# A change to a kernel

A Trainium2 kernel in raw Bass. Each change is traced through the code before it is run; then its result is given, and at the end why.

## The inputs

From the reference program:

~~~python
kernel_name = 'mk_seq_postln_d1_jaxref_r4_8d1ddb'
~~~

The reference program's inputs, by name, type and shape:

~~~text
L0_attn_x: float32 [4, 1024, 512]
L0_attn_Wq: float32 [512, 1024]
L0_attn_Wk: float32 [512, 256]
L0_attn_Wv: float32 [512, 256]
L0_attn_Wo: float32 [1024, 512]
L0_attn_lambda_q1: float32 [32]
L0_attn_lambda_k1: float32 [32]
L0_attn_lambda_q2: float32 [32]
L0_attn_lambda_k2: float32 [32]
L0_attn_gn_w: float32 [1024]
L0_attn_gn_b: float32 [1024]
L0_ffn_W_up: float32 [2048, 512]
L0_ffn_W_gate: float32 [2048, 512]
L0_ffn_W_down: float32 [512, 2048]
~~~

## The kernel

This version passes the check below. Parts that the changes do not touch are left out, as marked.

~~~python
import math
from collections import namedtuple
from contextlib import ExitStack
import numpy as np
import concourse.bass as bass
from concourse import mybir
F32, F32R, F16, BF16 = mybir.dt.float32, mybir.dt.float32r, mybir.dt.float16, mybir.dt.bfloat16
F8, I32 = mybir.dt.float8e4, mybir.dt.int32
ACT = mybir.ActivationFunctionType
ALU = mybir.AluOpType
AX = mybir.AxisListType
B, T, D = 4, 1024, 512
H, KV, DH = 16, 4, 32
E = 2048
P = 128
NT = T // P
DC = D // P
EB = E // P
BANK = 512
# ... lines 20 to 29 left out
NH = B * H * NT
DUOS = NH // 2
CHUNKS = NH // 16
STEP = namedtuple("STEP", "b c t r duo")
T_ORDER = (7, 0, 6, 1, 5, 2, 4, 3)
def step_of(n):
    chunk, at = divmod(n, 16)
    return STEP(chunk // 8, chunk % 8, T_ORDER[at // 4 * 2 + at % 2], at // 2 % 2, 2 * (n // 4) + n % 2)
STEPS = [step_of(n) for n in range(NH)]
def heads_of(duo):
    n = 4 * (duo // 2) + duo % 2
    return n, n + 2
def turns(n):
    return STEPS[n].t // 4 + 1
# ... lines 44 to 49 left out
SCORE_AFTER = {}
# ... lines 51 to 62 left out
PIECES = {"xT": 1, "E": 2, "O": 2, "V": 2, "wo": 4, "x1T": 1, "up": 1, "gate": 1, "y": 2}
COST = {"xT": 0.44, "E": 1.72, "O": 1.72, "V": 1.72, "wo": 1.72, "x1T": 0.44, "up": 1.73, "gate": 1.73, "y": 1.73}
PROJECT_BY = 390
# ... lines 66 to 71 stand in the diff
        x = [JOB("xT", b, h, p, j) for j in range(4)]
        if units[0] == "v":
# ... lines 74 to 97 left out
PROJECTION = projection_jobs()
MIXING = [j for _b in range(B) for j in mixing_jobs(_b)]
OF_KIND = {_kind: [j for j in PROJECTION + MIXING if j.kind == _kind] for _kind in PIECES}
V_JOBS, O_JOBS, X_JOBS = OF_KIND["V"], OF_KIND["O"], OF_KIND["xT"]
ROT = {j: i for i, j in enumerate(O_JOBS)}
# ... lines 103 to 108 left out
LN_JOBS = [j for j in MIXING if j.kind == "wo" or j.kind == "y" and j.i == 1]
# ... lines 110 to 115 left out
def y_last(b):
    return JOB("y", b, 1, 1, 3)
# ... lines 118 to 138 stand in the diff
        return 0.29 + 0.00083 * width(a)
    if what == "evict":
        return 0.11 + 0.107 * blocks_of(a, b)
    if what == "minimum":
        return 0.15 + 0.00105 * width(a)
# ... lines 144 to 160 stand in the diff
    if what == "scores":
        g, duo = a // 32, STEPS[a].duo
        out = [ITEM("load q", duo), ITEM("load k", g)]
        held = SCORE_AFTER[2 * a + b]
        if held:
# ... lines 166 to 175 stand in the diff
        out = [ITEM("moments", a)]
    elif what == "variance":
# ... lines 178 to 181 left out
        kind = a.kind
# ... lines 183 to 185 left out
        elif kind in "EO":
# ... lines 187 to 193 left out
        elif kind in ("up", "gate"):
# ... lines 195 to 197 left out
    elif what == "evict":
        out = [ITEM("turn", a, b)]
        back = a - (6 if a % 2 else 4)
        if back >= 0:
            out.append(ITEM("values", STEPS[back].duo))
# ... lines 203 to 209 stand in the diff
            out.append(ITEM("store v", V_JOBS[VJ[a] - 1]))
        if a.kind == "up":
# ... lines 212 to 216 left out
    elif what == "sum":
        out = [ITEM("load weight", a, 0)]
    elif what == "load x":
# ... lines 220 to 230 stand in the diff
        out = [ITEM("lambda sums")]
    elif what == "minus lambda":
# ... lines 233 to 239 left out
    elif what == "combine":
        out = [ITEM("factor", a)]
    elif what == "empty":
# ... lines 243 to 253 stand in the diff
            out.append(ITEM("copy", a))
        if a in LN and LN[a] >= 4:
# ... lines 256 to 271 stand in the diff
        out = [ITEM("sum", PREP - 1)]
    elif what == "scales":
        out = [ITEM("totals")]
    elif what == "constants":
        out = [ITEM("scales")]
    elif what == "ternary":
# ... lines 278 to 285 stand in the diff
        out = [ITEM("empty", a)]
    elif what == "rotate":
        out = [ITEM("empty", a)]
    elif what == "low":
# ... lines 290 to 295 stand in the diff
        out = [ITEM("copy", a)]
    elif what == "load q":
        b0, c, t, _, _ = STEPS[heads_of(a)[0]]
        out = [stored(b0, t // 4, 2 + c // 2)]
# ... lines 300 to 312 stand in the diff
            out.append(ITEM("fill", JOB("wo", (a - 2) // 8, 0, (a - 2) % 8, 0), 3))
    elif what == "load wo":
# ... lines 315 to 327 left out
def stored(b, h, u):
    return ITEM("store rotated", O_JOBS[ROT_OF[b, h, u]])
# ... lines 330 to 332 left out
STRINGS = {
    "pe": [[ITEM("scores", n, m) for n, m in _maps], [ITEM("turn", n, h) for n, h in _halves],
# ... lines 335 to 341 stand in the diff
            [ITEM("load x", i) for i in range(len(X_JOBS) - X_FIRST)], [ITEM("load w", i) for i in range(len(WLOADS))]],
    "dve": [[ITEM("minimum", n, m) for n, m in _maps],
# ... lines 344 to 356 stand in the diff
           [ITEM("store a", c) for c in range(CHUNKS)], [ITEM("load a", i) for i in range(B * NT)],
           [ITEM("store out", j) for j in OF_KIND["y"] if j.i == 1],
           [ITEM("load wo", b, c) for b in range(B - 1) for c in range(8)], [ITEM("load wo", B - 1, c) for c in range(8)],
           [ITEM("load x1", b, k) for b in range(B) for k in range(4)], [ITEM("load weight", i) for i in range(2 * PREP)]],
}
# ... lines 362 to 376 stand in the diff
    current = None
    small = None
# ... lines 379 to 381 left out
    for job in reversed(PROJECTION):
# ... lines 383 to 390 left out
        if item in ready_of:
            return ready_of[item]
        r = 0.0
        for other in after(item):
# ... lines 395 to 402 left out
    def next_fill(now):
        nonlocal at_128
        if current is not None:
            item = ITEM("fill", *current)
# ... lines 407 to 413 left out
        if ip < len(PROJECTION):
# ... lines 415 to 418 left out
            item = ITEM("fill", PROJECTION[ip], 0)
# ... lines 420 to 422 left out
        if im < len(MIXING):
            item = ITEM("fill", MIXING[im], 0)
# ... lines 425 to 430 left out
        r, _, item = min((c for c in choice if c[0] <= soon + 0.5), key=lambda c: c[1])
        return r, item
    def choose(e):
        now = free[e]
        heads = []
        for s, string in enumerate(STRINGS[e]):
            if at[e][s] < len(string):
                item = string[at[e][s]]
# ... lines 439 to 446 left out
                if any(other not in end for other in others):
                    continue
# ... lines 449 to 454 stand in the diff
                        continue
                    r = max(r, bank_free[m])
# ... lines 457 to 469 left out
    while True:
# ... lines 471 to 474 left out
        start, e, (_, _, item, s) = min(picks, key=lambda p: p[0])
        what, a, b = item
        done = start + takes(item)
        free[e] = done
        end[item] = done + (LANDS[what] if what in LANDS else HAND_OVER[e])
        order[e].append(item)
        if s is not None:
# ... lines 482 to 487 stand in the diff
            bank_uses[m] += 1
            bank_free[m] = None
        elif what == "evict":
            bank_free[where[ITEM("turn", a, b)][0]] = end[item]
        elif what == "fill":
# ... lines 493 to 502 left out
            current = (a, b + 1) if b + 1 < PIECES[a.kind] else None
        elif what == "copy" and a.kind in ("xT", "V") or what == "empty":
# ... lines 505 to 512 stand in the diff
    out_tiles = out.rearrange("b (t p) d -> b t p d", p=P)
# ... lines 514 to 520 left out
    with ctx:
        def sb(name, shape, dt=F32):
            return ctx.enter_context(nc.sbuf_tensor(name, shape, dt))
        def sem(name):
            return ctx.enter_context(nc.semaphore(name))
# ... lines 526 to 528 left out
        ident = sb("ident", [P, P])
# ... lines 530 to 542 left out
        cs = sb("cs", [P, 2, T])
        t4 = sb("t4", [P, 4, BANK])
        hl = sb("hl", [P, 4, BANK])
# ... lines 546 to 548 left out
        vkv = sb("vkv", [P, 2, NT, 64])
# ... lines 550 to 555 left out
        linv = sb("linv", [P, 8, 2])
# ... lines 557 to 564 stand in the diff
        gsm = sb("gsm", [P, 8])
# ... lines 566 to 572 left out
        x1 = sb("x1", [P, NT, D])
# ... lines 574 to 589 left out
        S = [ctx.enter_context(nc.psum_tensor(f"S{m}", [P, 2, BANK], F32)) for m in range(2)]
        F = [ctx.enter_context(nc.psum_tensor(f"F{m}", [P, BANK], F32)) for m in range(3)]
        PV = ctx.enter_context(nc.psum_tensor("PV", [P, BANK], F32))
# ... lines 593 to 600 left out
        s_wo_late = sem("s_wo_late")
# ... lines 602 to 608 stand in the diff
        s_rast = [sem(f"s_rast{k}") for k in range(2)]
# ... lines 610 to 625 left out
        s_rot = sem("s_rot")
        s_hi = sem("s_hi")
        s_lo = sem("s_lo")
# ... lines 629 to 635 left out
        s_score = sem("s_score")
# ... lines 637 to 639 left out
        s_comb = sem("s_comb")
# ... lines 641 to 646 stand in the diff
        s_gm = sem("s_gm")
# ... lines 648 to 652 left out
        def freed(eng, job):
            bank, use = BANK_OF[job]
            eng.wait_ge(s_ffree[bank], use + 1)
# ... lines 656 to 661 stand in the diff
            if t >= 4:
# ... lines 663 to 670 left out
        def dt_of(n):
            return dt_short[:, n // 2 % 3, :, :] if n % 2 else dt_long[:, n // 2 % 2, :, :]
# ... lines 673 to 676 left out
        def _(sp):
            def store_rotated(job):
                u = ROT[job]
                dst = dk[job.b] if job.j == 0 else dq[job.b, job.j - 2]
                sp.wait_ge(s_lo, u + 1)
                sp.dma_start(dst[:, :, :, job.h * BANK:(job.h + 1) * BANK].rearrange("a (e i) m t -> (i m) (a e) t", e=2),
                             hl[:, :, :]).then_inc(s_hlst, 16)
            def store_v(job):
                freed(sp, job)
                t = 4 * job.h + 2 * job.j
                sp.dma_start(dv[job.b, t:t + 2].rearrange("t p d -> p t d"), v_home(VJ[job])).then_inc(s_vst, 16)
            def load_q(duo):
                n = heads_of(duo)[0]
                b, c, t, _, _ = STEPS[n]
                sp.wait_ge(s_hlst, 16 * (ROT_OF[b, t // 4, 2 + c // 2] + 1))
                if duo >= 4:
                    sp.wait_ge(s_score, 2 * heads_of(duo - 4)[1] + 2)
                at = 4 * (c % 2)
                src = dq[b, c // 2, :, :, at:at + 4, t * P:(t + 1) * P].rearrange("a d m t -> (a d) m t")
                for half in range(2):
                    sp.dma_start(qstk[64 * half:64 * half + 64, duo % 4, :, :], src).then_inc(s_qin[duo % 4], 16)
# ... lines 698 to 705 stand in the diff
            def load_v(g):
                b, kv = divmod(g, KV)
                sp.wait_ge(s_vst, 16 * 4 * (b + 1))
                if g >= 2:
                    sp.wait_ge(s_pv, 16 * (g - 1))
                sp.dma_start(vkv[:, g % 2, :, :], dv[b, :, :, 64 * kv:64 * kv + 64].rearrange("t p d -> p t d"))\
                    .then_inc(s_vin[g % 2], 16)
            def store_attention(chunk):
                sp.wait_ge(s_norm, chunk + 1)
                sp.dma_start(da[chunk // 8, chunk % 8], ra[:, chunk % 2, :]).then_inc(s_rast[chunk % 2], 16)
            def load_a(i):
                b, k = divmod(i, NT)
                if k == 0:
                    for slot in range(2):
                        sp.wait_ge(s_rast[slot], 16 * 4 * (b + 1))
                if i >= 2:
                    b2, k2 = divmod(i - 2, NT)
                    sp.wait_ge(s_ffull, INDEX[JOB("wo", b2, 0, k2, 0)] + 1)
# ... lines 724 to 784 left out
            for half in range(2):
                sp.wait_ge(s_out[half], 16 * 4 * B)
        @block.tensor
        def _(pe):
            def turn(n, half):
                bank, use = BANK_OF[ITEM("turn", n, half)]
                if half == 0:
                    pe.wait_ge(s_comb, n + 1)
                if use:
                    pe.wait_ge(s_ffree[bank], use)
                for k in range(min(4, STEPS[n].t + 1 - 4 * half)):
# ... lines 796 to 801 stand in the diff
                if r == 0 and m == 0:
                    pe.wait_ge(s_qin[duo % 4], 32 * (duo // 4 + 1))
# ... lines 804 to 809 left out
                for h in range(parts):
                    last = nc.tensor.matmul(slot[:, h, :], qstk[:, duo % 4, 2 * r + m, :].bitcast(F32R),
                                            kstk[:, g % 2, m, h * w:(h + 1) * w].bitcast(F32R), start=True, stop=True)
                last.then_inc(s_score, 1)
            def values(duo):
                first, second = heads_of(duo)
# ... lines 816 to 820 left out
                turned(pe, second, turns(second) - 1)
                if duo:
# ... lines 823 to 833 stand in the diff
                last_piece = piece == PIECES[job.kind] - 1
                if piece == 0 and use:
                    pe.wait_ge(s_ffree[which], use)
                if job.kind == "xT":
# ... lines 838 to 844 left out
                    for c in range(DC):
                        last = nc.tensor.transpose(bank[:, c * P:(c + 1) * P], tile[:, c * P:(c + 1) * P], ident[:, :])
                elif job.kind in ("E", "O"):
# ... lines 848 to 850 left out
                    at = 0 if job.kind == "E" else P
                    for c in range(2 * piece, 2 * piece + 2):
                        last = nc.tensor.matmul(bank[:, :], wr[:, job.i % 2, c, at:at + P], xT[:, c, :],
                                                start=c == 0, stop=c == DC - 1)
                elif job.kind == "V":
# ... lines 856 to 858 left out
                    at = (2 * job.j + piece) * P
                    for c in range(DC):
                        last = nc.tensor.matmul(bank[:, piece * 256:(piece + 1) * 256], xT[:, c, at:at + P],
                                                wr[:, job.i % 2, c, :], start=c == 0, stop=c == DC - 1)
                elif job.kind == "wo":
# ... lines 864 to 871 left out
                    for c in range(2 * piece, 2 * piece + 2):
                        last = nc.tensor.matmul(bank[:, :], at_sb[:, i % 2, c, :], w[:, c, :], start=c == 0, stop=c == 7)
                elif job.kind == "x1T":
                    pe.wait_ge(s_ln, LN1[job.b, job.i] + 1)
                    for c in range(DC):
                        last = nc.tensor.transpose(bank[:, c * P:(c + 1) * P], x1[:, job.i, c * P:(c + 1) * P], ident[:, :])
                elif job.kind in ("up", "gate"):
# ... lines 879 to 883 left out
                    for c in range(DC):
                        for part in (x1_hi, x1_lo):
                            last = nc.tensor.matmul(bank[:, :], w[:, c, job.i * P:(job.i + 1) * P],
# ... lines 887 to 928 left out
        def _(act):
# ... lines 930 to 954 left out
            def copy(job):
# ... lines 956 to 978 left out
            def hidden_high(job):
                f = HID[job]
                freed(act, job)
                nc.scalar.activation(hid[:, 0, job.i % 8, :], th[:, f % NTH, :], ACT.Copy).then_inc(s_hhi, 1)
            for what, a, b in ORDER["act"]:
                if what == "exponent":
                    exponent(a, b)
# ... lines 986 to 995 stand in the diff
                    hidden_high(a)
                elif what == "normalise":
# ... lines 998 to 1003 left out
                    load_x(a)
# ... lines 1005 to 1011 stand in the diff
                    act.dma_start(gn_sb[:, :, :], gn).then_inc(s_gn, 16)
                elif what == "side":
# ... lines 1014 to 1030 left out
        def _(pool):
            done = [0]
            def link(ins):
# ... lines 1034 to 1039 stand in the diff
                ins.then_inc(s_const, 1)
                pool.wait_ge(s_const, made[0])
# ... lines 1042 to 1056 left out
            for what, a, b in ORDER["pool"]:
                if what == "factor":
                    duo = STEPS[a].duo
                    pool.wait_ge(s_exp, 2 * a + 2)
                    link(nc.gpsimd.tensor_tensor(linv[:, a % 8, :], lsum[:, a % 4, :], mone, ALU.pow))
# ... lines 1062 to 1073 stand in the diff
                elif what == "rsqrt":
                    i = LN[a]
                    pool.wait_ge(s_var, i + 1)
                    veps = lmv[:, i % 4, 1:2]
                    link(nc.gpsimd.tensor_scalar(veps, veps, LN_EPS, None, ALU.add))
                    link(nc.gpsimd.tensor_tensor(lrs[:, i % 4:i % 4 + 1], veps, mhalf, ALU.pow))
# ... lines 1080 to 1091 stand in the diff
                    link(nc.gpsimd.tensor_tensor(gsm[:, 4:5], gsm[:, 3:4], mhalf, ALU.pow))
# ... lines 1093 to 1098 stand in the diff
        def _(dve):
            chain = [0]
# ... lines 1101 to 1104 left out
            def neg_max(n, m):
# ... lines 1106 to 1112 left out
                if m == 0 and n >= 4:
                    dve.wait_ge(s_tb, TURN[n - 4, turns(n - 4) - 1] + 1)
                if m == 1 and n >= 2:
                    dve.wait_ge(s_comb, n - 1)
                dve.wait_ge(s_score, u + 1)
                nc.vector.tensor_tensor_reduce(out, slot, mask, -1.0, -NEG, ALU.add, ALU.min,
                                               nmax[:, u % 8:u % 8 + 1]).then_inc(s_negmax, 1)
            def high_part(u):
                dve.wait_ge(s_rot, u + 1)
                if u:
                    dve.wait_ge(s_hlst, 16 * u)
                nc.vector.tensor_scalar(hl[:, 0:2, :].bitcast(I32), t4[:, 0:2, :].bitcast(I32), HI_BITS, None,
                                        ALU.bitwise_and).then_inc(s_hi, 1)
# ... lines 1126 to 1133 left out
            def empty(job):
# ... lines 1135 to 1137 left out
                free = s_ffree[which]
                if job.kind in ("E", "O"):
# ... lines 1140 to 1160 stand in the diff
                    nc.vector.tensor_tensor(x1[:, job.i, :], bank[:, :], x1[:, job.i, :], ALU.add).then_inc(free, 1)
                    variance(job)
                elif job.kind == "x1T":
                    dve.wait_ge(s_xhi, X1T[job] + 1)
                    cols = slice(job.i * P, (job.i + 1) * P)
                    nc.vector.scalar_tensor_tensor(x1_lo[:, :, cols], bank[:, :].rearrange("p (c q) -> p c q", c=DC), XS,
                                                   x1_hi[:, :, cols], ALU.mult, ALU.subtract).then_inc(free, 1)
# ... lines 1168 to 1172 left out
                elif job.kind == "gate":
# ... lines 1174 to 1176 left out
                    nc.vector.scalar_tensor_tensor(th[:, f % NTH, :], th[:, f % NTH, :], 0.5 / (XS * XS * HS), bank[:, :],
                                                   ALU.mult, ALU.mult).then_inc(free, 1)
# ... lines 1179 to 1185 left out
            for what, a, b in ORDER["dve"]:
                if what == "minimum":
                    neg_max(a, b)
                elif what == "combine":
                    w = width(a)
                    dve.wait_ge(s_coef, a + 1)
                    nc.vector.scalar_tensor_tensor(e1_of(a)[:, 0:w], e2_of(a)[:, 0:w], coef[:, a % 2:a % 2 + 1],
# ... lines 1193 to 1206 stand in the diff
                    nc.vector.bn_stats(gst[:, 0, :], ra[:, a % 2, 0:BANK])
                    link(nc.vector.bn_stats(gst[:, 1, :], ra[:, a % 2, BANK:T]))
                    nc.vector.bn_aggr(gmv[:, :], gst[:, :, :].rearrange("p h s -> p (h s)")).then_inc(s_gmv, 1)
                elif what == "spread":
# ... lines 1211 to 1216 left out
                    nc.vector.tensor_tensor(gsm[:, 2:3], gsm[:, 1:2], gmv[:, 1:2], ALU.add).then_inc(s_rv, 1)
                elif what == "deviation":
                    dve.wait_ge(s_gv, a + 1)
                    nc.vector.tensor_scalar(gsm[:, 3:4], PV[:, 257:258], LN_EPS, None, ALU.add).then_inc(s_gve, 1)
                elif what == "lambda sums":
                    dve.wait_ge(s_lamin, 16)
                    link(nc.vector.tensor_tensor(lamp[:, :, :], lamv[:, :, 0, :], lamv[:, :, 1, :], ALU.mult))
                    nc.vector.tensor_reduce(lams, lamp[:, :, :], AX.X, ALU.add).then_inc(s_lam, 1)
                elif what == "minus lambda":
                    dve.wait_ge(s_lamexp, 1)
                    nc.vector.scalar_tensor_tensor(neglam[:, :], lame[:, 1:2], -LAMBDA_INIT, lame[:, 0:1],
                                                   ALU.add, ALU.subtract).then_inc(s_neglam, 1)
# ... lines 1229 to 1257 left out
def kernel(**inputs):
# ... lines 1259 to 1270 left out
    args = [nc.dram_tensor(n, a.shape, mybir.dt.from_np(a.dtype), kind="ExternalInput").ap() for n, a in arrays.items()]
    args.append(nc.dram_tensor("out", (B, T, D), F32, kind="ExternalOutput").ap())
# ... lines 1273 to 1275 left out
~~~

## The check

Each version is built for the chip and then run in the instruction-level simulator with its race detector on. The run must end, and the outputs must be finite and agree with the reference within bounds. A version can fail by a data race, a semaphore race, a deadlock, NaN or inf, wrong values, a read of memory that it has not written, or a refusal by the build. The simulator fills memory that was never written with NaN and refuses most reads of bytes that still belong to an earlier tile.

## Change 1, to the kernel above

~~~diff
--- before.py
+++ after.py
@@ -66,6 +66,7 @@
 ROT_FIRST = 4
 X_FIRST = 12
 PREP = 24
+KEYS_AT = 8
 def projection_jobs():
     out = []
     for p, (b, h, units) in enumerate(PASSES):
@@ -118,21 +119,23 @@
 ITEM = namedtuple("ITEM", "what a b", defaults=(0, 0))
 ABS_AT = [2 * i for i in range(PREP)]
 TERN_AT = [55 + 3 * i for i in range(PREP)]
-HAND_OVER = {"pe": 0.3, "act": 0.5, "dve": 0.2, "pool": 0.4}
+HAND_OVER = {"pe": .2, "act": .3, "dve": .2, "pool": .2}
 LANDS = {"load q": 3.1, "load k": 5.5, "load v": 4.5, "store v": 3.9, "store rotated": 5.2, "store a": 3.5, "load a": 4.4,
-         "store out": 2.5, "load wo": 4.0, "load x1": 6.0, "load weight": 4.5, "load x": 3.7, "load w": 4.2, "load rope": 6.0, "load lambda": 5.0, "load first": 2.5}
+         "store out": 2.5, "load wo": 4.0, "load x1": 6.0, "load weight": 4.5, "load x": 3.7, "load w": 4.2, "load rope": 5.0, "load lambda": 5.0, "load first": 2.5}
 def width(n):
     return (STEPS[n].t + 1) * P
 def blocks_of(n, half):
     return min(4, STEPS[n].t + 1 - 4 * half)
+def with_sums(n, half):
+    return STEPS[n].r == 1 and half == turns(n) - 1
 def takes(item):
     what, a, b = item
     if what == "scores":
         return 0.00043 * width(a) + 0.09
     if what == "turn":
-        return 0.109 * blocks_of(a, b) + 0.06
+        return 0.109 * (blocks_of(a, b) + with_sums(a, b)) + 0.06
     if what == "values":
-        return 0.22 * (STEPS[heads_of(a)[0]].t + 1) + 0.2
+        return 0.22 * (STEPS[heads_of(a)[0]].t + 1) + 0.1
     if what == "fill":
         return COST[a.kind] + 0.02
     if what == "exponent":
@@ -144,17 +147,16 @@
     if what == "combine":
         return 0.22 + 0.00102 * width(a)
     if what == "empty":
-        first = a.kind == "O" and ROT[a] < ROT_FIRST
-        return {"E": 1.25, "O": 5.2 if first else 1.25, "wo": 1.5, "x1T": 0.61, "up": 0.61, "gate": 0.61,
+        return {"E": 1.25, "O": 1.25, "wo": 1.5, "x1T": 0.61, "up": 0.61, "gate": 0.61,
                 "y": 1.55 if a.i else 0.67}[a.kind]
     if what == "factor":
         return 1.45 if STEPS[a].r else 1.15
     return {"mean": 0.2, "variance": 0.2, "totals": 0.2, "inverses": 0.2, "copy": 0.55, "hidden": 0.55, "sum": 1.1,
-            "lambda": 0.3, "normalise": 0.65, "high": 0.63, "product": 0.22, "moments": 1.55,
+            "lambda": 0.3, "normalise": 0.65, "high": 0.63, "early": 3.1, "product": 0.22, "moments": 1.55,
             "spread": 0.5, "deviation": 0.16, "ternary": 1.25, "all sums": 0.3, "scales": 0.3, "constants": 0.7, "minus lambda": 0.2,
             "load q": 1.0, "load k": 1.9, "load first": 0.5, "load x1": 0.5, "load wo": 0.48, "load a": 0.5, "store v": 0.45,
             "store rotated": 0.45, "store a": 0.45, "store out": 0.5, "load weight": 0.5, "load v": 0.5, "load lambda": 0.8, "lambda sums": 0.5,
-            "hidden low": 1.32, "rsqrt": 1.5, "rotate": 2.9, "low": 2.6, "group": 2.9, "side": 1.1}.get(what, 0.06)
+            "hidden low": 1.32, "rsqrt": 1.5, "rotate": 1.35, "low": 1.3, "group": 1.5, "settle": 1.25, "side": 1.1}.get(what, 0.06)
 def after(item):
     what, a, b = item
     out = []
@@ -166,10 +168,11 @@
             out.append(ITEM("minimum", *divmod(held - 1, 2)))
     elif what == "turn":
         out = [ITEM("combine", a)]
+        if with_sums(a, b) and STEPS[a].duo >= 2:
+            out.append(ITEM("inverses", STEPS[a].duo - 2))
     elif what == "values":
         first, second = heads_of(a)
-        out = [ITEM("load v", a // 16), ITEM("evict", first, turns(first) - 1), ITEM("evict", second, turns(second) - 1),
-               ITEM("factor", second)]
+        out = [ITEM("load v", a // 16), ITEM("evict", first, turns(first) - 1), ITEM("evict", second, turns(second) - 1)]
         if a:
             out.append(ITEM("product", a - 1))
     elif what == "mean":
@@ -203,7 +206,8 @@
     elif what == "exponent":
         out = [ITEM("minimum", a, b)]
     elif what == "inverses":
-        out = [ITEM("values", a)] + [ITEM("product", a - 1)] * (a > 0)
+        second = heads_of(a)[1]
+        out = [ITEM("turn", second, turns(second) - 1)] + [ITEM("product", a - 2)] * (a >= 2)
     elif what == "copy":
         out = [ITEM("fill", a, PIECES[a.kind] - 1)]
         if a.kind == "V" and VJ[a] >= 3:
@@ -220,11 +224,11 @@
         out = [ITEM("fill", X_JOBS[X_FIRST + a - 2], 0)] if a >= 2 else []
     elif what == "load w":
         last = W_LAST[a - 2]
-        out = [ITEM("fill", last, PIECES[last.kind] - 1)] if a >= 2 else [ITEM("copy", X_JOBS[0])] * a
+        out = [ITEM("fill", last, PIECES[last.kind] - 1)] if a >= 2 else [ITEM("load rope", 0)] * a
     elif what == "load first":
         out = [ITEM("fill", X_JOBS[1], 0)] if a >= 4 else []
     elif what in ("load rope", "load lambda"):
-        out = [ITEM("copy", X_JOBS[1 if what == "load rope" else 3])]
+        out = [ITEM("copy", X_JOBS[2 * a if what == "load rope" else 3])]
     elif what == "lambda sums":
         out = [ITEM("load lambda")]
     elif what == "lambda":
@@ -243,11 +247,9 @@
         out = [ITEM("fill", a, PIECES[a.kind] - 1)]
         if a.kind == "E":
             u = ROT[JOB("O", a.b, a.h, a.i, a.j)]
-            out.append(ITEM("load rope"))
+            out.append(ITEM("load rope", a.h))
             if u:
-                out.append(ITEM("empty" if u <= ROT_FIRST else "low", O_JOBS[u - 1]))
-        elif a.kind == "O" and 0 < ROT[a] < ROT_FIRST:
-            out.append(ITEM("store rotated", O_JOBS[ROT[a] - 1]))
+                out.append(ITEM("early", O_JOBS[u - 1]) if u <= ROT_FIRST else ITEM("low", O_JOBS[u - 1], 1))
         elif a.kind == "wo":
             out.append(ITEM("load x1", a.b, a.i // 2))
         elif a.kind in ("x1T", "up"):
@@ -256,16 +258,18 @@
             out.append(ITEM("normalise", LN_JOBS[LN[a] - 4]))
     elif what == "normalise":
         out = [ITEM("rsqrt", a)]
+    elif what == "early":
+        out = [ITEM("empty", a)] + [ITEM("store rotated", O_JOBS[ROT[a] - 1])] * (ROT[a] > 0)
     elif what == "high":
-        out = [ITEM("rotate", a), ITEM("store rotated", O_JOBS[ROT[a] - 1])]
+        out = [ITEM("rotate", a, 1), ITEM("store rotated", O_JOBS[ROT[a] - 1])]
     elif what == "product":
-        out = [ITEM("inverses", a)]
+        out = [ITEM("inverses", a), ITEM("values", a)]
         if a % 8 == 0 and a >= 16:
             out.append(ITEM("store a", a // 8 - 2))
     elif what == "moments":
         out = [ITEM("product", 8 * a + 7)]
     elif what == "spread":
-        out = [ITEM("mean", a)] + [ITEM("group", a - 1)] * (a > 0)
+        out = [ITEM("mean", a)] + [ITEM("settle", a - 1)] * (a > 0)
     elif what == "deviation":
         out = [ITEM("variance", a)]
     elif what == "all sums":
@@ -278,8 +282,9 @@
         out = [ITEM("side", a)]
     elif what == "factor":
         out = [ITEM("exponent", a, 1), ITEM("minus lambda")]
-        if STEPS[a].r and STEPS[a].duo >= 3:
-            out.append(ITEM("values", STEPS[a].duo - 3))
+        if STEPS[a].r and STEPS[a].duo >= 2:
+            second = heads_of(STEPS[a].duo - 2)[1]
+            out.append(ITEM("turn", second, turns(second) - 1))
     elif what == "hidden low":
         out = [ITEM("hidden", a)]
     elif what == "rsqrt":
@@ -290,6 +295,8 @@
         out = [ITEM("high", a)]
     elif what == "group":
         out = [ITEM("deviation", a)]
+    elif what == "settle":
+        out = [ITEM("group", a)]
     elif what == "side":
         out = [ITEM("load weight", PREP + a, 0), ITEM("constants")] + [ITEM("ternary", a - 2)] * (a >= 2)
     elif what == "store v":
@@ -300,13 +307,15 @@
         if a >= 4:
             out.append(ITEM("scores", heads_of(a - 4)[1], 1))
     elif what == "load k":
-        out = [stored(a // KV, 1, 0)] + [ITEM("scores", 32 * (a - 1) - 1, 1)] * (a >= 2)
+        out = [stored(a // KV, 1, 0)]
+        if a:
+            out.append(ITEM("scores", 32 * (a - 1) - 1 if a >= 2 else KEYS_AT, 1))
     elif what == "load v":
         out = [ITEM("store v", V_JOBS[4 * (a // KV) + 3])] + [ITEM("values", 16 * (a - 1) - 1)] * (a >= 2)
     elif what == "store rotated":
-        out = [ITEM("empty" if ROT[a] < ROT_FIRST else "low", a)]
+        out = [ITEM("early", a) if ROT[a] < ROT_FIRST else ITEM("low", a, 1)]
     elif what == "store a":
-        out = [ITEM("group", a)]
+        out = [ITEM("settle", a)]
     elif what == "load a":
         out = [ITEM("store a", 8 * (a // 8) + 7)]
         if a >= 2:
@@ -335,7 +344,7 @@
            [ITEM("values", duo) for duo in range(DUOS)],
            [ITEM(what, c) for c in range(CHUNKS) for what in ("mean", "variance")], [ITEM("totals")]],
     "act": [[ITEM("exponent", n, m) for n, m in _maps], [ITEM("evict", n, h) for n, h in _halves],
-            [ITEM("inverses", duo) for duo in range(DUOS)], [ITEM("load rope")], [ITEM("load lambda")], [ITEM("lambda")],
+            [ITEM("inverses", duo) for duo in range(DUOS)], [ITEM("load rope", h) for h in range(2)], [ITEM("load lambda")], [ITEM("lambda")],
             *[[ITEM("copy", j) for j in OF_KIND[kind]] for kind in ("xT", "V", "x1T", "up")],
             [ITEM("hidden", j) for j in OF_KIND["gate"]], [ITEM("normalise", j) for j in LN_JOBS], [ITEM("sum", i) for i in range(PREP)],
             [ITEM("side", i) for i in range(PREP)],
@@ -344,13 +353,14 @@
             [ITEM("combine", n) for n in _heads], [ITEM("product", duo) for duo in range(DUOS)],
             *[[ITEM("empty", j) for j in PROJECTION + MIXING if j.kind in kinds]
               for kinds in ("EO", ("x1T",), ("up", "gate"), ("wo", "y"))],
-            [ITEM("high", j) for j in O_JOBS[ROT_FIRST:]],
+            [ITEM("early", j) for j in O_JOBS[:ROT_FIRST]], [ITEM("high", j) for j in O_JOBS[ROT_FIRST:]],
             [ITEM(what, c) for c in range(CHUNKS) for what in ("moments", "spread", "deviation")],
             [ITEM("lambda sums"), ITEM("minus lambda")], [ITEM("all sums"), ITEM("scales"), ITEM("constants")],
             [ITEM("ternary", i) for i in range(PREP)]],
     "pool": [[ITEM("factor", n) for n in _heads], [ITEM("hidden low", j) for j in OF_KIND["gate"]],
-             [ITEM("rsqrt", j) for j in LN_JOBS], [ITEM("rotate", j) for j in O_JOBS[ROT_FIRST:]],
-             [ITEM("low", j) for j in O_JOBS[ROT_FIRST:]], [ITEM("group", c) for c in range(CHUNKS)]],
+             [ITEM("rsqrt", j) for j in LN_JOBS],
+             *[[ITEM(what, j, part) for j in O_JOBS[ROT_FIRST:] for part in range(2)] for what in ("rotate", "low")],
+             [ITEM(what, c) for c in range(CHUNKS) for what in ("group", "settle")]],
     "sp": [[ITEM("load first", t) for t in range(8)], [ITEM("store v", j) for j in V_JOBS],
            [ITEM("store rotated", j) for j in O_JOBS], [ITEM("load q", duo) for duo in range(DUOS)],
            [ITEM("load k", g) for g in range(B * KV)], [ITEM("load v", g) for g in range(B * KV)],
@@ -362,15 +372,17 @@
 FIRST = {"scores": (0, 0.4), "mean": (1, 0.1), "variance": (1, 0.1), "totals": (1, 0.1), "turn": (2, 0.25),
          "values": (3, 0.2), "fill": (4, 0.0)}
 AHEAD = {"minimum": 1.0, "exponent": 1.0, "evict": 1.5, "inverses": 1.0, "factor": 2.0, "combine": 0.6, "empty": 3.0, "copy": 2.0,
-         "sum": -1.5, "ternary": -1.5, "side": -1.0, "rsqrt": 1.0, "product": 0.5, "load q": 2.0}
+         "sum": -1.5, "ternary": -1.5, "side": -1.0, "rsqrt": 1.0, "product": 0.5, "load q": 2.0, "store rotated": 3.0}
 NTH = 4
-PACE = 4.0
+PACE = 4.05
+LONG = ("rotate", "low", "settle", "hidden low")
 READER = {"mean": "spread", "variance": "deviation", "totals": "constants"}
 def in_order():
     engine_of = {item: e for e, strings in STRINGS.items() for s in strings for item in s}
     at = {e: [0] * len(strings) for e, strings in STRINGS.items()}
     free = {e: 3.0 for e in STRINGS}
     order = {e: [] for e in STRINGS}
+    held, factors = {}, 0
     end, ready_of, jobs, spot = {}, {}, [], {}
     bank_free, bank_uses = [0.0] * 3, [0] * 3
     where = {}
@@ -449,6 +461,11 @@
                 r = max([r] + [end[other] for other in others])
                 if item.what == "scores" and item.a and item.b == 0:
                     r = max(r, end[ITEM("scores")] + PACE * item.a)
+                if item.what in LONG and factors:
+                    other = ITEM("combine", factors - 1)
+                    if other not in end:
+                        continue
+                    r = max(r, end[other])
                 if item.what == "turn":
                     m = bank()
                     if m is None:
@@ -482,6 +499,10 @@
             at[e][s] += 1
         if what in READER:
             small = item
+        if what in LONG:
+            held[item] = factors
+        if what == "factor":
+            factors = a + 1
         if what == "turn":
             m = bank()
             where[item] = m, bank_uses[m]
@@ -505,8 +526,8 @@
             bank_free[where[a][0]] = end[item]
     assert len(jobs) == len(PROJECTION) + len(MIXING)
     assert all(at[e][s] == len(string) for e, strings in STRINGS.items() for s, string in enumerate(strings))
-    return order, jobs, where
-ORDER, JOBS, BANK_OF = in_order()
+    return order, jobs, where, held
+ORDER, JOBS, BANK_OF, HELD = in_order()
 INDEX = {job: k for k, job in enumerate(JOBS)}
 def layer_kernel(nc, x, w_proj, wo, lams_in, gn, w_up, w_gate, w_down, rope, out):
     x_tiles = x.rearrange("(n p) d -> n p d", p=P)
@@ -557,8 +578,8 @@
         coef = sb("coef", [P, 2])
         dt_long = sb("dt_long", [P, 2, NT, P])
         dt_short = sb("dt_short", [P, 3, NT // 2, P])
-        r_sb = sb("r_sb", [P, P])
-        wide = sb("wide", [P, 3, 2, 64])
+        r_sb = sb("r_sb", [P, 2, P])
+        wide = sb("wide", [P, 2, 2, 64])
         ra = sb("ra", [P, 2, T])
         gst = sb("gst", [P, 2, 6])
         gmv = sb("gmv", [P, 2])
@@ -602,7 +623,7 @@
         s_xr = [sem(f"s_xr{k}") for k in range(4)]
         s_wt = [sem(f"s_wt{k}") for k in range(4)]
         s_lamin = sem("s_lamin")
-        s_cs = sem("s_cs")
+        s_cs = [sem(f"s_cs{k}") for k in range(2)]
         s_gn = sem("s_gn")
         s_hlst = sem("s_hlst")
         s_vst = sem("s_vst")
@@ -641,6 +662,7 @@
         s_tb = sem("s_tb")
         s_pv = sem("s_pv")
         s_wide = sem("s_wide")
+        s_rows = sem("s_rows")
         s_rcopy = sem("s_rcopy")
         s_pvfree = sem("s_pvfree")
         s_gmv = sem("s_gmv")
@@ -656,6 +678,9 @@
         def turned(eng, n, half):
             bank, use = BANK_OF[ITEM("turn", n, half)]
             eng.wait_ge(s_ffree[bank], use + 1)
+        def rows_of(duo):
+            at = (P, 2 * P + 8)[duo % 2]
+            return PV[:, at:at + P]
         def bank_of(n, m):
             t = STEPS[n].t
             w = (t + 1) * P
@@ -698,8 +723,8 @@
             def load_k(g):
                 b, kv = divmod(g, KV)
                 sp.wait_ge(s_hlst, 16 * (ROT_OF[b, 1, 0] + 1))
-                if g >= 2:
-                    sp.wait_ge(s_score, 64 * (g - 1))
+                if g:
+                    sp.wait_ge(s_score, 64 * (g - 1) if g >= 2 else 2 * KEYS_AT + 2)
                 for part in range(4):
                     src = dk[b, part // 2, :, 2 * kv:2 * kv + 2, :]
                     sp.dma_start(kstk[32 * part:32 * part + 32, g % 2, :, :], src).then_inc(s_kin[g % 2], 16)
@@ -796,6 +821,13 @@
                     col = (4 * half + k) * P
                     last = nc.tensor.transpose(F[bank][:, k * P:(k + 1) * P], e1_of(n)[:, col:col + P], ident[:, :])
                 last.then_inc(s_tb, 1)
+                if with_sums(n, half):
+                    duo = STEPS[n].duo
+                    pe.wait_ge(s_wide, duo + 1)
+                    if duo >= 2:
+                        pe.wait_ge(s_rcopy, duo - 1)
+                    nc.tensor.transpose(rows_of(duo), wide[:, duo % 2, :, :].rearrange("p r d -> p (r d)"), ident[:, :])\
+                        .then_inc(s_rows, 1)
             def scores(n, m):
                 b, c, t, r, duo = STEPS[n]
                 g = n // 32
@@ -823,11 +855,9 @@
                     pe.wait_ge(s_pvfree, duo)
                 for kb in range(t + 1):
                     for r, n in enumerate((first, second)):
-                        nc.tensor.matmul(PV[64 * r:64 * r + 64, 0:P], vkv[:, g % 2, kb, :], dt_of(n)[:, kb, :],
-                                         start=kb == 0, stop=kb == t)
-                pe.wait_ge(s_wide, duo + 1)
-                nc.tensor.transpose(PV[:, P:2 * P], wide[:, duo % 3, :, :].rearrange("p r d -> p (r d)"), ident[:, :])\
-                    .then_inc(s_pv, 1)
+                        last = nc.tensor.matmul(PV[64 * r:64 * r + 64, 0:P], vkv[:, g % 2, kb, :], dt_of(n)[:, kb, :],
+                                                start=kb == 0, stop=kb == t)
+                last.then_inc(s_pv, 1)
             def fill(job, piece):
                 which, use = BANK_OF[job]
                 bank = F[which]
@@ -986,10 +1016,10 @@
                 elif what == "evict":
                     evict(a, b)
                 elif what == "inverses":
-                    act.wait_ge(s_pv, a + 1)
-                    if a:
-                        act.wait_ge(s_pvfree, a)
-                    nc.scalar.activation(r_sb[:, :], PV[:, P:2 * P], ACT.Copy).then_inc(s_rcopy, 1)
+                    act.wait_ge(s_rows, a + 1)
+                    if a >= 2:
+                        act.wait_ge(s_pvfree, a - 1)
+                    nc.scalar.activation(r_sb[:, a % 2, :], rows_of(a), ACT.Copy).then_inc(s_rcopy, 1)
                 elif what == "copy":
                     copy(a)
                 elif what == "hidden":
@@ -1005,7 +1035,8 @@
                 elif what == "load w":
                     load_w(a)
                 elif what == "load rope":
-                    act.dma_start(cs[:, :, :], rope).then_inc(s_cs, 16)
+                    half = slice(a * BANK, (a + 1) * BANK)
+                    act.dma_start(cs[:, :, half], rope[:, :, half]).then_inc(s_cs[a], 16)
                 elif what == "load lambda":
                     act.dma_start(lamv[:, :, :, :], lams_in.rearrange("(o a) b d -> o a b d", o=1)
                                   .broadcast_to((P, 2, 2, DH))).then_inc(s_lamin, 16)
@@ -1034,6 +1065,9 @@
                 done[0] += 1
                 ins.then_inc(s_plink, 1)
                 pool.wait_ge(s_plink, done[0])
+            def combined(item):
+                if HELD[item]:
+                    pool.wait_ge(s_comb, HELD[item])
             made = [0]
             def const(ins):
                 made[0] += 1
@@ -1062,12 +1096,13 @@
                     nc.gpsimd.tensor_scalar(coef[:, a % 2:a % 2 + 1], lsum[:, a % 4, 0:1], linv[:, a % 8, 1:2],
                                             neglam[:, :], ALU.mult, ALU.mult).then_inc(s_coef, 1)
                     if STEPS[a].r:
-                        if duo >= 3:
-                            pool.wait_ge(s_pv, duo - 2)
-                        nc.gpsimd.tensor_copy(wide[:, duo % 3, :, :], linv[:, (a - 2) % 8:a % 8 + 1:2, 0:1]
+                        if duo >= 2:
+                            pool.wait_ge(s_rows, duo - 1)
+                        nc.gpsimd.tensor_copy(wide[:, duo % 2, :, :], linv[:, (a - 2) % 8:a % 8 + 1:2, 0:1]
                                               .broadcast_to((P, 2, 64))).then_inc(s_wide, 1)
                 elif what == "hidden low":
                     f, eb = HID[a], a.i % 8
+                    combined(ITEM("hidden low", a))
                     pool.wait_ge(s_hhi, f + 1)
                     nc.gpsimd.tensor_tensor(hid[:, 1, eb, :], th[:, f % NTH, :], hid[:, 0, eb, :], ALU.subtract)\
                         .then_inc(s_hlo, 1)
@@ -1080,12 +1115,19 @@
                     mean = lmv[:, i % 4, 0:1]
                     nc.gpsimd.tensor_scalar(mean, mean, lrs[:, i % 4:i % 4 + 1], -1.0, ALU.mult, ALU.mult).then_inc(s_rstd, 1)
                 elif what == "rotate":
-                    freed(pool, a)
-                    nc.gpsimd.tensor_tensor(t4[:, 0, :], t4[:, 0, :], t4[:, 2, :], ALU.subtract)
-                    nc.gpsimd.tensor_tensor(t4[:, 1, :], t4[:, 1, :], t4[:, 3, :], ALU.add).then_inc(s_rot, 1)
+                    combined(ITEM("rotate", a, b))
+                    if b == 0:
+                        freed(pool, a)
+                        nc.gpsimd.tensor_tensor(t4[:, 0, :], t4[:, 0, :], t4[:, 2, :], ALU.subtract)
+                    else:
+                        nc.gpsimd.tensor_tensor(t4[:, 1, :], t4[:, 1, :], t4[:, 3, :], ALU.add).then_inc(s_rot, 1)
                 elif what == "low":
-                    pool.wait_ge(s_hi, ROT[a] + 1)
-                    nc.gpsimd.tensor_tensor(hl[:, 2:4, :], t4[:, 0:2, :], hl[:, 0:2, :], ALU.subtract).then_inc(s_lo, 1)
+                    combined(ITEM("low", a, b))
+                    if b == 0:
+                        pool.wait_ge(s_hi, ROT[a] + 1)
+                        nc.gpsimd.tensor_tensor(hl[:, 2, :], t4[:, 0, :], hl[:, 0, :], ALU.subtract)
+                    else:
+                        nc.gpsimd.tensor_tensor(hl[:, 3, :], t4[:, 1, :], hl[:, 1, :], ALU.subtract).then_inc(s_lo, 1)
                 elif what == "group":
                     c = a % 8
                     pool.wait_ge(s_gve, a + 1)
@@ -1093,6 +1135,8 @@
                     link(nc.gpsimd.tensor_tensor(gsm[:, 5:6], gsm[:, 4:5], gn_sb[:, 0, c:c + 1], ALU.mult))
                     link(nc.gpsimd.tensor_tensor(gsm[:, 6:7], gsm[:, 0:1], gsm[:, 5:6], ALU.mult))
                     link(nc.gpsimd.tensor_tensor(gsm[:, 7:8], gn_sb[:, 1, c:c + 1], gsm[:, 6:7], ALU.subtract))
+                elif what == "settle":
+                    combined(ITEM("settle", a))
                     nc.gpsimd.tensor_scalar(ra[:, a % 2, :], ra[:, a % 2, :], gsm[:, 5:6], gsm[:, 7:8],
                                             ALU.mult, ALU.add).then_inc(s_norm, 1)
         @block.vector
@@ -1140,21 +1184,14 @@
                     u = ROT[JOB("O", job.b, job.h, job.i, job.j)]
                     cos, sin = (cs[:, j, job.h * BANK:(job.h + 1) * BANK] for j in range(2))
                     s = 1.0 if job.j == 0 else SCALE
-                    if u == 0:
-                        dve.wait_ge(s_cs, 16)
-                    elif job.kind == "E":
-                        dve.wait_ge(s_lo, u)
+                    if job.kind == "E":
+                        dve.wait_ge(s_cs[job.h], 16)
+                        if u:
+                            dve.wait_ge(s_lo, u)
                     dve.wait_ge(s_ffull, k + 1)
                     at, first, second = (0, cos, sin) if job.kind == "E" else (2, sin, cos)
                     nc.vector.scalar_tensor_tensor(t4[:, at, :], bank[:, :], s, first, ALU.mult, ALU.mult)
                     nc.vector.scalar_tensor_tensor(t4[:, at + 1, :], bank[:, :], s, second, ALU.mult, ALU.mult).then_inc(free, 1)
-                    if job.kind == "O" and u < ROT_FIRST:
-                        freed(dve, job)
-                        nc.vector.tensor_tensor(t4[:, 0, :], t4[:, 0, :], t4[:, 2, :], ALU.subtract)
-                        nc.vector.tensor_tensor(t4[:, 1, :], t4[:, 1, :], t4[:, 3, :], ALU.add).then_inc(s_rot, 1)
-                        high_part(u)
-                        dve.wait_ge(s_hi, u + 1)
-                        nc.vector.tensor_tensor(hl[:, 2:4, :], t4[:, 0:2, :], hl[:, 0:2, :], ALU.subtract).then_inc(s_lo, 1)
                 elif job.kind == "wo":
                     dve.wait_ge(s_ffull, k + 1)
                     dve.wait_ge(s_xr[job.i // 2], 16 * (job.b + 1))
@@ -1193,14 +1230,22 @@
                                                    e1_of(a)[:, 0:w], ALU.mult, ALU.add).then_inc(s_comb, 1)
                 elif what == "empty":
                     empty(a)
+                elif what == "early":
+                    freed(dve, a)
+                    nc.vector.tensor_tensor(t4[:, 0, :], t4[:, 0, :], t4[:, 2, :], ALU.subtract)
+                    nc.vector.tensor_tensor(t4[:, 1, :], t4[:, 1, :], t4[:, 3, :], ALU.add).then_inc(s_rot, 1)
+                    high_part(ROT[a])
+                    dve.wait_ge(s_hi, ROT[a] + 1)
+                    nc.vector.tensor_tensor(hl[:, 2:4, :], t4[:, 0:2, :], hl[:, 0:2, :], ALU.subtract).then_inc(s_lo, 1)
                 elif what == "high":
                     high_part(ROT[a])
                 elif what == "product":
                     t, chunk = STEPS[heads_of(a)[0]].t, a // 8
                     dve.wait_ge(s_rcopy, a + 1)
+                    dve.wait_ge(s_pv, a + 1)
                     if a % 8 == 0 and chunk >= 2:
                         dve.wait_ge(s_rast[chunk % 2], 16 * (chunk // 2))
-                    nc.vector.tensor_tensor(ra[:, chunk % 2, t * P:(t + 1) * P], PV[:, 0:P], r_sb[:, :], ALU.mult)\
+                    nc.vector.tensor_tensor(ra[:, chunk % 2, t * P:(t + 1) * P], PV[:, 0:P], r_sb[:, a % 2, :], ALU.mult)\
                         .then_inc(s_pvfree, 1)
                 elif what == "moments":
                     dve.wait_ge(s_pvfree, 8 * a + 8)
~~~

### Trace

1. Hunks in order.
- `KEYS_AT = 8`: early gate for `load k` 1.
- `HAND_OVER`, `LANDS`, `takes`, `with_sums`: the cost model, plus a sums transpose attached to the last `turn` of an `r == 1` head.
- `after`: new or changed edges for `turn`, `values`, `inverses`, `product`, `load w`, `load rope`, `early`, `settle`, `factor`, `load k`, and the split `rotate`/`low`.
- `STRINGS`, `LONG`, `held`, `HELD`: scheduler lists and a count of factors issued before each long Pool item.
- `r_sb` becomes two slots, `wide` goes from three to two, `s_cs` becomes a pair, and `s_rows` and `rows_of` are new.
- `load_k` waits on `s_score` for g = 1.
- `turn` writes `rows_of(duo)` in PV, and `values` increments `s_pv` on its last matmul.
- `inverses` reads `rows_of(a)` into `r_sb[:, a % 2, :]`, and `product` also waits on `s_pv`.
- Rope is loaded in halves. Pool gains `combined`, two-part `rotate`/`low`, and `settle`. DVE gains `early`.

2. Space. `r_sb` was 512 bytes per partition and is now 1024. `wide` was 3·2·64·4 = 1536 and is now 1024. The net growth is zero. No PSUM tensor is added. `rows_of` gives columns 128..255 for even duos and 264..391 for odd ones, inside a 512-column bank. Column 257, read by `deviation`, lies between them. The columns used by `totals` are left out.

3. Do the `s_rows` counts match the duos? `heads_of` gives (0,2), (1,3), (4,6), (5,7), so second heads run 2, 3, 6, 7 and ascend. One turn per second head satisfies `half == turns(n) - 1`, and t = 7 gives half 1. Each such turn increments once, so duo d brings `s_rows` to d+1, provided `_halves` ascends by head; its lines are left out. This closes on `ITEM("turn", n, h) for n, h in _halves` and the increment in `turn`.

4. The `wide` ring. Duo 0 fills slot 0, duo 1 slot 1, duo 2 slot 0 again after `pool.wait_ge(s_rows, duo - 1)` = 1, meaning duo 0's transpose is complete. Duo 63 waits for 62, which covers duo 61. PE reads after `s_wide >= duo + 1`. `linv` is linked before the copy. Closed.

5. The PV row slots. Duo 2 rewrites columns 128..255 after `pe.wait_ge(s_rcopy, 1)`, so `inverses` 0 has finished. Duo 63 waits for 62, which means `inverses` 61. ACT reads after `s_rows >= a + 1`. Closed by `pe.wait_ge(s_rcopy, duo - 1)`.

6. The `r_sb` slots. `inverses` 2 writes slot 0 after `s_pvfree >= 1`, meaning `product` 0 is done. `product` a waits `s_rcopy >= a + 1`. Closed.

7. PV[:, 0:P]. `values(duo)` waits `s_pvfree >= duo`, and `product` waits `s_pv >= a + 1`. The increment now sits on the r = 1 matmul at kb = t. The Trainium skill's TensorE page states that matmuls complete in program order, so the r = 0 half has landed too. Older waits on `s_pv`, such as `load_v`'s 16(g−1), keep their meaning.

8. Can the sums transpose damage a running accumulation? The Trainium skill's PSUM page says a `first_mm` clears bits over the bank for the quadrants written, not data. `values` issues its whole loop inside one function and `turn` is another item on the same queue, so the transpose falls before or after a group, never inside it. Finished data stays. Closed.

9. Is PV now touched by two engines at once? After `values(d)` PE may issue the sums transpose of d+1, which waits on `s_wide`, `s_comb` and `s_rcopy >= d`, but not on `s_pvfree`. `product` d may be reading PV[:, 0:P] then. Likewise ACT may read rows while PE runs `values`. The bytes are disjoint: 0..127 against 128..255 or 264..391. The bank and quadrants are the same, and the Trainium skill's PSUM page calls a simultaneous access there a collision on hardware. In the old text `values` waited for the previous product before both its writes, so this overlap is new. It is an open risk: every byte-level overlap is ordered, while bank-level exclusion is not.

10. `rotate` in two parts. Part 0 waits `freed` and writes `t4[:, 0, :]`. Part 1 writes `t4[:, 1, :]` and increments `s_rot`. Can part 1 run while part 0's result is unsettled? The strings place part 1 after part 0 on Pool. Their bytes are disjoint, each elementwise op keeps a core on its own partitions, and the pair had one increment before. `low` follows the same form: part 0 waits `s_hi`, part 1 increments `s_lo` once per job. DVE's next E waits `s_lo >= u`. The counts stay one per job.

11. `early`. For jobs 0..3, DVE waits `freed`, subtracts and adds, increments `s_rot`, runs `high_part` with `s_hlst >= 16u`, waits `s_hi`, and increments `s_lo`. This is the removed block moved whole. The next E waits `s_lo >= u`, and `after` orders that E behind `early` on the same queue, so DVE does not block itself. Closed.

12. Rope. Half a is written by one DMA with `s_cs[a]` += 16, and E with h = a waits `s_cs[job.h] >= 16`. O of the same job reads the same half after E on DVE. Slices match: `job.h * BANK` against `a * BANK`. Closed.

13. `load k` 1 waits for 2·8+2 = 18 scores. Head 8 belongs to group 0, which uses `kstk` slot 0, so no score up to 18 needs slot 1. No cycle.

14. `HELD`. A long item is picked only once `ITEM("combine", factors - 1)` is in `end`, and `held[item] = factors`. The Pool wait `s_comb >= factors` therefore names a combine already placed. `combine` needs only its factor, placed earlier. The key `ITEM("hidden low", a)` has default b = 0, as in its string, and `rotate`/`low` use b in both places. Every `LONG` item passes the recording line. Closed.

15. Cycles through rows: turn(d) needs `inverses` d−2, which needs `product` d−4, which needs `values` d−4. All point backward and appear in `after`. `values` dropped its factor edge, but its second head's evicted turn implies it.

16. `settle` follows the last `link` of `group`, so `gsm[:, 5:6]` and `gsm[:, 7:8]` are complete. `spread` of the next chunk is scheduled after `settle`; its wait lines are left out.

17. Weighing. Every changed ring, count and order closes by bytes. The riskiest new access is the sums transpose into PV, closed on its own bytes by `pe.wait_ge(s_rcopy, duo - 1)`. What remains is the shared bank of step 9, which would appear as a bank conflict if the check objects to disjoint columns. With all overlapping bytes ordered, the forecast is a pass, with that conflict as the main alternative.

Verdict before the run: it passes the check (chance of passing: 62 in 100).

### Result

The version failed with a data race.

~~~text
PsumBankConflict: PSUM bank conflict (core 0): PE WRITE(PV) and the earlier Activation READ(PV) both use PSUM bank 7, partitions 0-31, and nothing orders them: the earlier instruction is Activation instruction #49 and engine PE is only synchronized with Activation instructions through #46.
Prior Instruction I-17328 : ACT Activation wait:S[s_rows]>=1 out=[dt.float32@r_sb_set:[[256, 128], [1, 128]]] in=[dt.float32@PV_set+128:[[512, 128], [1, 128]], 0, 1, 0] func=ActivationFunctionType.Copy  update:S[s_rcopy]++1
Current Instruction I-1940 :  PE Matmult wait:S[s_wide]>=2 out=[dt.float32@PV_set+264:[[512, 128], [1, 128]]] in=[dt.float32@ident_set:[[128, 128], [1, 128]], dt.float32@wide_set+128:[[256, 128], [1, 128]]] start_tensor_calc=True stop_tensor_calc=True is_transpose=True tile_size=(128, 128) tile_position=(0, 0)  update:S[s_rows]++1
~~~

## Trying a fix

Step 9 found it: duo 1's transpose, I-1940 (`s_wide` >= 2, PV+264), overlaps Activation #49, `inverses` 0 reading PV+128; PE knows Activation through #46. `product` reads face the same hazard. The rows need their own counted F-bank use, keeping PV off Activation.

~~~diff
--- before.py
+++ after.py
@@ -127,6 +127,4 @@
 def blocks_of(n, half):
     return min(4, STEPS[n].t + 1 - 4 * half)
-def with_sums(n, half):
-    return STEPS[n].r == 1 and half == turns(n) - 1
 def takes(item):
     what, a, b = item
@@ -134,5 +132,5 @@
         return 0.00043 * width(a) + 0.09
     if what == "turn":
-        return 0.109 * (blocks_of(a, b) + with_sums(a, b)) + 0.06
+        return 0.109 * (1 if b == 2 else blocks_of(a, b)) + 0.06
     if what == "values":
         return 0.22 * (STEPS[heads_of(a)[0]].t + 1) + 0.1
@@ -169,6 +167,6 @@
     elif what == "turn":
         out = [ITEM("combine", a)]
-        if with_sums(a, b) and STEPS[a].duo >= 2:
-            out.append(ITEM("inverses", STEPS[a].duo - 2))
+        if b == 2:
+            out = [ITEM("factor", a)] + [ITEM("product", STEPS[a].duo - 2)] * (STEPS[a].duo >= 2)
     elif what == "values":
         first, second = heads_of(a)
@@ -208,5 +206,5 @@
     elif what == "inverses":
         second = heads_of(a)[1]
-        out = [ITEM("turn", second, turns(second) - 1)] + [ITEM("product", a - 2)] * (a >= 2)
+        out = [ITEM("turn", second, 2)] + [ITEM("product", a - 2)] * (a >= 2)
     elif what == "copy":
         out = [ITEM("fill", a, PIECES[a.kind] - 1)]
@@ -285,5 +283,5 @@
         if STEPS[a].r and STEPS[a].duo >= 2:
             second = heads_of(STEPS[a].duo - 2)[1]
-            out.append(ITEM("turn", second, turns(second) - 1))
+            out.append(ITEM("turn", second, 2))
     elif what == "hidden low":
         out = [ITEM("hidden", a)]
@@ -343,5 +341,6 @@
     "pe": [[ITEM("scores", n, m) for n, m in _maps], [ITEM("turn", n, h) for n, h in _halves],
            [ITEM("values", duo) for duo in range(DUOS)],
-           [ITEM(what, c) for c in range(CHUNKS) for what in ("mean", "variance")], [ITEM("totals")]],
+           [ITEM(what, c) for c in range(CHUNKS) for what in ("mean", "variance")], [ITEM("totals")],
+           [ITEM("turn", heads_of(duo)[1], 2) for duo in range(DUOS)]],
     "act": [[ITEM("exponent", n, m) for n, m in _maps], [ITEM("evict", n, h) for n, h in _halves],
             [ITEM("inverses", duo) for duo in range(DUOS)], [ITEM("load rope", h) for h in range(2)], [ITEM("load lambda")], [ITEM("lambda")],
@@ -511,4 +510,6 @@
         elif what == "evict":
             bank_free[where[ITEM("turn", a, b)][0]] = end[item]
+        elif what == "inverses":
+            bank_free[where[ITEM("turn", heads_of(a)[1], 2)][0]] = end[item]
         elif what == "fill":
             if b == 0:
@@ -664,5 +665,4 @@
         s_wide = sem("s_wide")
         s_rows = sem("s_rows")
-        s_rcopy = sem("s_rcopy")
         s_pvfree = sem("s_pvfree")
         s_gmv = sem("s_gmv")
@@ -680,6 +680,5 @@
             eng.wait_ge(s_ffree[bank], use + 1)
         def rows_of(duo):
-            at = (P, 2 * P + 8)[duo % 2]
-            return PV[:, at:at + P]
+            return BANK_OF[ITEM("turn", heads_of(duo)[1], 2)][0]
         def bank_of(n, m):
             t = STEPS[n].t
@@ -818,15 +817,14 @@
                 if use:
                     pe.wait_ge(s_ffree[bank], use)
+                if half == 2:
+                    duo = STEPS[n].duo
+                    pe.wait_ge(s_wide, duo + 1)
+                    nc.tensor.transpose(F[bank][:, 0:P], wide[:, duo % 2, :, :].rearrange("p r d -> p (r d)"), ident[:, :])\
+                        .then_inc(s_rows, 1)
+                    return
                 for k in range(min(4, STEPS[n].t + 1 - 4 * half)):
                     col = (4 * half + k) * P
                     last = nc.tensor.transpose(F[bank][:, k * P:(k + 1) * P], e1_of(n)[:, col:col + P], ident[:, :])
                 last.then_inc(s_tb, 1)
-                if with_sums(n, half):
-                    duo = STEPS[n].duo
-                    pe.wait_ge(s_wide, duo + 1)
-                    if duo >= 2:
-                        pe.wait_ge(s_rcopy, duo - 1)
-                    nc.tensor.transpose(rows_of(duo), wide[:, duo % 2, :, :].rearrange("p r d -> p (r d)"), ident[:, :])\
-                        .then_inc(s_rows, 1)
             def scores(n, m):
                 b, c, t, r, duo = STEPS[n]
@@ -1020,5 +1018,6 @@
                     if a >= 2:
                         act.wait_ge(s_pvfree, a - 1)
-                    nc.scalar.activation(r_sb[:, a % 2, :], rows_of(a), ACT.Copy).then_inc(s_rcopy, 1)
+                    nc.scalar.activation(r_sb[:, a % 2, :], F[rows_of(a)][:, 0:P], ACT.Copy)\
+                        .then_inc(s_ffree[rows_of(a)], 1)
                 elif what == "copy":
                     copy(a)
@@ -1242,5 +1241,5 @@
                 elif what == "product":
                     t, chunk = STEPS[heads_of(a)[0]].t, a // 8
-                    dve.wait_ge(s_rcopy, a + 1)
+                    turned(dve, heads_of(a)[1], 2)
                     dve.wait_ge(s_pv, a + 1)
                     if a % 8 == 0 and chunk >= 2:
~~~

PV keeps only PE and DVE, as ordered before by `s_pvfree` and the small readers. Each rows transpose takes one F-bank use, waits `s_ffree`, and `inverses` frees it; `product` waits for that same count. `wide` and `r_sb` rings keep their waits. The risks are scheduler lines left out, which likely treat `turn` items generically, added demand on three banks, and a fault hidden elsewhere in the change. A pass is more likely than not. Chance of passing: 70 in 100.

The patched version passed the check.

The run confirms that the patch closes the bank conflict; it was not run on a chip. It cures the fault: the rows have their own counted F-bank use, so Activation's row copy leaves PV. It gives up the transpose riding in PV with the last `turn`, and competes for three banks. "Step 9 found it" is too broad: step 9 named other pairs. "The small readers" guesses at left-out lines.

## Why change 1 failed

The PSUM page of the Trainium skill decides the case: two engines must be ordered per bank and 32-partition quadrant, not per byte.

Before the change, the transpose in `values` stood behind `pe.wait_ge(s_pvfree, duo)`. `product` waited for `s_rcopy` before raising `s_pvfree`, so that wait covered the ACT and the DVE read of the previous duo.

A chip would be harmed when the accesses overlap in time: that page records TensorE-write with ScalarE-read collisions raising an error at disjoint columns, and mostly wrong data for the reader. This kernel on a chip: not run.

The trace in hindsight. Step 9 found the mechanism and left it as an open risk: "every byte-level overlap is ordered, while bank-level exclusion is not". Step 17 then left open whether the check objects to disjoint columns, though the check as described names no such limit.

Step 9 missed the reported pair, duo d+1's transpose against `inverses` d. It named `product` d against that transpose, and the row read against `values`. Putting duo = 1 in `if duo >= 2:` shows that no `s_rcopy` wait guards duo 1's transpose; for later duos, `duo - 1` covers `inverses` up to duo−2 only. It missed a further pair as well: beside `s_rows`, `inverses` a waits at most for `s_pvfree` >= a − 1, so its read of PV can meet the read by `product` a−1, and the PSUM page counts two engines' reads of one bank and quadrant as a collision too.

Step 5 closed on slot reuse alone. It holds for bytes, but should have asked who else uses PV's bank. Step 17 then let "closes by bytes" stand for safety and ranked an unordered pair below a pass.

The other pairs are likely faults too, though no run reported them. The patched version has none of them: the transpose writes an F bank, which `inverses` reads and then frees, so neither touches PV.

To carry over. When a change adds or moves an access to a PSUM tensor, as the two column slots do here, check each cross-engine pair by bank and quadrant, two reads included. A wait that only protects reuse of the same columns (`duo - 1` here) leaves the neighbouring slot's reader unordered.
